# A change to a kernel

A Trainium2 kernel in Tile for eight cores. Each change is traced through the code before it is run; then its result is given, and at the end why.

## The inputs

From the reference program:

~~~python
kernel_name = 'mk_seq_postln_d1_jaxref_r8_20844c'
_drawn_inputs = setup_float32
def setup_float32(seed: int=0):
    np.random.seed(seed)
    _w = jnp.asarray
    def _L0_attn_setup():
        import jax, jax.numpy as jnp
        import numpy as np
        HEADS = 16
        SEGS = 8
        def _rotate_half(x):
            x1, x2 = jnp.split(x, 2, axis=-1)
            return jnp.concatenate([-x2, x1], axis=-1)
        def _split_heads(t, h):
            b, n, dim = t.shape
            d = dim // h
            return t.reshape(b, n, h, d).transpose(0, 2, 1, 3).reshape(b * h, n, d)
        def _merge_heads(t, b, h):
            c, n, d = t.shape
            return t.reshape(b, h, n, d).transpose(0, 2, 1, 3).reshape(b, n, h * d)
        key = jax.random.key(0)
        ks = jax.random.split(key, 5)
        b, n, dim = (2, 512, 128)
        x = jax.random.normal(ks[0], (b, n, dim), dtype=jnp.float32)
        w = lambda k: jax.random.normal(k, (dim, dim), dtype=jnp.float32) * 0.02
        return {'x': x, 'Wq': w(ks[1]), 'Wkv': w(ks[2]), 'Wo': w(ks[3]), 'bo': jnp.zeros((dim,), jnp.float32), 'Wo0': w(ks[4]), 'bo0': jnp.zeros((dim,), jnp.float32)}
    _L0_attn_in = _L0_attn_setup()
    def _L0_ffn_setup():
        import jax, jax.numpy as jnp
        import numpy as np
        B, S, H, F, E = (4, 256, 128, 512, 8)
        key = jax.random.key(0)
        ks = jax.random.split(key, 8)
        s = 1.0 / np.sqrt(H)
        sf = 1.0 / np.sqrt(F)
        return {'x': jax.random.normal(ks[0], (B, S, H), jnp.float32), 'wr': jax.random.uniform(ks[1], (H, E), jnp.float32, -s, s), 'br': jax.random.uniform(ks[2], (E,), jnp.float32, -s, s), 'w1': jax.random.uniform(ks[3], (E, H, F), jnp.float32, -s, s), 'b1': jax.random.uniform(ks[4], (E, F), jnp.float32, -s, s), 'w2': jax.random.uniform(ks[5], (E, F, H), jnp.float32, -sf, sf), 'b2': jax.random.uniform(ks[6], (E, H), jnp.float32, -sf, sf)}
    _L0_ffn_in = _L0_ffn_setup()
    _d = {'L0_attn_x': _L0_attn_in['x'], 'L0_attn_Wq': _L0_attn_in['Wq'], 'L0_attn_Wkv': _L0_attn_in['Wkv'], 'L0_attn_Wo': _L0_attn_in['Wo'], 'L0_attn_bo': _L0_attn_in['bo'], 'L0_attn_Wo0': _L0_attn_in['Wo0'], 'L0_attn_bo0': _L0_attn_in['bo0'], 'L0_ffn_wr': _L0_ffn_in['wr'], 'L0_ffn_br': _L0_ffn_in['br'], 'L0_ffn_w1': _L0_ffn_in['w1'], 'L0_ffn_b1': _L0_ffn_in['b1'], 'L0_ffn_w2': _L0_ffn_in['w2'], 'L0_ffn_b2': _L0_ffn_in['b2']}
    _x0 = _d['L0_attn_x']
    _d['L0_attn_x'] = jax.random.normal(jax.random.fold_in(jax.random.key(0), 1), (32, 256, 128), dtype=_x0.dtype)
    del _x0
    return _d
def setup_float32(seed=0):
    import zlib
    import numpy as np
    out = dict(_drawn_inputs(seed))
    spreads = {'L0_attn_bo': (0.0, 0.1), 'L0_attn_bo0': (0.0, 0.1)}
    factors = {'L0_attn_Wq': 8.0,
     'L0_attn_Wkv': 2.697,
     'L0_attn_Wo': 2.929,
     'L0_attn_Wo0': 5.347,
     'L0_ffn_b1': 3.136}
    for name, (base, spread) in spreads.items():
        noise = np.random.default_rng([zlib.crc32(name.encode()), seed]).standard_normal(out[name].shape)
        drawn = base * np.exp(spread * noise) if base else spread * noise
        out[name] = jnp.asarray(drawn.astype(out[name].dtype))
    for name, factor in factors.items():
        out[name] = (out[name] * factor).astype(out[name].dtype)
    return out
def setup_inputs():
    return {k: jnp.asarray(v).astype(jnp.bfloat16) for k, v in setup_float32(0).items()}
~~~

## The kernel

This version passes the check below.

~~~python
import ml_dtypes
import numpy as np
import concourse.bass as bass
from concourse import mybir
from concourse.libnrt import ArmIdentity, get_dma_mask_from_physical
BF = mybir.dt.bfloat16
F16 = mybir.dt.float16
F32 = mybir.dt.float32
U16 = mybir.dt.uint16
A = mybir.AluOpType
F = mybir.ActivationFunctionType
X = mybir.AxisListType.X
def input_shard_spec():
    return {"L0_attn_x": (("core_a", "core_b", "hbm"), None, None)}
def _consts():
    n, d = 256, 8
    inv = (1.0 / np.float32(10000.0) ** (np.arange(0, d, 2, dtype=np.float32) / d)).astype(np.float32)
    fr = np.arange(n, dtype=np.float32)[:, None] * inv[None, :]
    rot = np.concatenate([fr, fr], -1)
    cos, sin = np.cos(rot), np.sin(rot)
    sgn = np.where(np.arange(d) < d // 2, -1.0, 1.0)
    p = np.arange(128)
    cosT = cos[:, p % 8].T
    sinT = (sin * sgn[None, :])[:, p % 8].T
    ident = np.eye(128)
    ltri = (p[:, None] < p[None, :]) * 1.0
    k = p % 32
    q = np.arange(512) % 32
    m = np.arange(128)
    mkl = np.where(k[:, None] > 0, m[None, :] % 64 == 32 + k[:, None], m[None, :] < 32) * 1.0
    mkr = np.where(k[:, None] > 0, q[None, :] < k[:, None], np.arange(512)[None, :] < 128) * -1e30
    sel = np.zeros((128, 128))
    sel[0, :16] = 1
    sel[1, 16:] = 1
    eb = np.broadcast_to(np.tile(np.arange(8), 4)[None], (128, 32))
    cen = np.eye(128) - 1.0 / 128
    b = np.concatenate([cosT, sinT, mkl, mkr, ltri, sel, eb, cen], 1).astype(ml_dtypes.bfloat16)
    rm = np.stack([((p % 32) // 8 == r) * 1.0 for r in range(4)], 1)
    slot = np.concatenate([np.broadcast_to(p[:, None], (128, 1)), -np.broadcast_to(p[:, None], (128, 7))], 1)
    row0 = np.stack([(p > 0) * 1.0, (p == 0) * 1.0], 1)
    f = np.concatenate([rm, np.broadcast_to(np.arange(8.0)[None], (128, 8)), slot, row0], 1).astype(np.float32)
    io = np.concatenate([np.broadcast_to(np.arange(1024.0)[None], (128, 1024)), ident], 1).astype(np.float16)
    return b, f, io, np.repeat(rm, 256, 1).astype(ml_dtypes.bfloat16)
def kernel(tc, ins, outs):
    nc = tc.nc
    V, S, G, P = nc.vector, nc.scalar, nc.gpsimd, nc.tensor
    ET = mybir.EngineType
    out = outs[0]
    cb, cf, cio, crm = _consts()
    cb_d = nc.inline_tensor(cb, name="cb")
    cf_d = nc.inline_tensor(cf, name="cf")
    crm_d = nc.inline_tensor(crm, name="crm")
    cio_d = nc.inline_tensor(cio, name="cio")
    x = ins["L0_attn_x"]
    with (
        nc.allow_low_precision(reason="bf16 operands"),
        tc.sbuf_pool(name="w", bufs=1) as wp,
        tc.sbuf_pool(name="r", bufs=2) as rp,
        tc.sbuf_pool(name="slow", bufs=1) as ctx_sl,
        tc.psum_pool(name="ps", bufs=2) as psS,
        tc.psum_pool(name="pb", bufs=4) as psB,
    ):
        def bank(nm="bk", dt=F32, w=512):
            return psB.tile([128, w], dt, name=nm, tag="bk")
        def bank2(nm="b2"):
            return psS.tile([128, 2, 512], F32, name=nm, tag="b2")
        xs = wp.tile([128, 4, 2, 128], BF, name="xs")
        xf = x[:, :, :].rearrange("b (p c) d -> p b c d", c=2)
        cst = wp.tile([128, 1568], BF, name="cst")
        cstf = wp.tile([128, 22], F32, name="cstf")
        io16 = wp.tile([128, 1152], F16, name="io16")
        rmk = wp.tile([128, 1024], BF, name="rmk")
        wst = wp.tile([128, 2, 128], BF, name="wst")
        wr = wp.tile([128, 8], BF, name="wr")
        br = wp.tile([128, 8], BF, name="br")
        wo = wp.tile([128, 2, 136], BF, name="wo")
        bias2 = wp.tile([128, 136], BF, name="bias2")
        V.memset(bias2[:], 0.0)
        w1 = wp.tile([128, 8, 512], BF, name="w1")
        w2 = wp.tile([128, 8, 4, 128], BF, name="w2")
        w1r = wp.tile([128, 8, 512], BF, name="w1r")
        b2 = wp.tile([128, 8, 128], BF, name="b2")
        b2n = wp.tile([8, 128], BF, name="b2n")
        nc.sync.dma_start(out=xs[:, 0, :, :], in_=xf[:, 0, :, :])
        nc.sync.dma_start(out=wst[:, 0, :], in_=ins["L0_attn_Wkv"][:, :])
        nc.sync.dma_start(out=cst[:, 0:512], in_=cb_d[:, 0:512])
        nc.sync.dma_start(out=wst[:, 1, :], in_=ins["L0_attn_Wq"][:, :])
        nc.sync.dma_start(out=cstf[:], in_=cf_d[:, :])
        nc.sync.dma_start(out=xs[:, 1:4, :, :], in_=xf[:, 1:4, :, :])
        nc.sync.dma_start(out=rmk[:], in_=crm_d[:, :])
        nc.sync.dma_start(out=cst[:, 512:1568], in_=cb_d[:, 512:1568])
        nc.sync.dma_start(out=wo[:, 0, 0:128], in_=ins["L0_attn_Wo0"][:, :])
        nc.sync.dma_start(out=wo[:, 1, 0:128], in_=ins["L0_attn_Wo"][:, :])
        nc.sync.dma_start(out=wr[:], in_=ins["L0_ffn_wr"][:, :])
        nc.sync.dma_start(out=bias2[0:1, 0:128], in_=ins["L0_attn_bo0"][:].unsqueeze(0))
        nc.sync.dma_start(out=bias2[1:2, 0:128], in_=ins["L0_attn_bo"][:].unsqueeze(0))
        nc.sync.dma_start(out=br[:], in_=ins["L0_ffn_br"][:].unsqueeze(0).broadcast_to([128, 8]))
        nc.sync.dma_start(out=io16[:], in_=cio_d[:, :])
        for h in range(2):
            q = slice(4 * h, 4 * h + 4)
            nc.sync.dma_start(out=w1[1:128, q, :], in_=ins["L0_ffn_w1"][q, 1:128, :].rearrange("e h f -> h e f"))
            nc.sync.dma_start(out=w1[0:1, q, :], in_=ins["L0_ffn_b1"][q, :].unsqueeze(0))
            nc.sync.dma_start(out=w1r[1:128, q, :], in_=ins["L0_ffn_w1"][q, 0:1, :].rearrange("o h f -> h o f").broadcast_to([127, 4, 512]))
        for h in range(2):
            nc.sync.dma_start(
                out=w2[:, 4 * h : 4 * h + 4, :, :].rearrange("p e k d -> p (e k) d"),
                in_=ins["L0_ffn_w2"][4 * h : 4 * h + 4].rearrange("e (k p) d -> p (e k) d", p=128),
            )
        nc.sync.dma_start(out=b2[:], in_=ins["L0_ffn_b2"][:, :].unsqueeze(0).broadcast_to([128, 8, 128]))
        nc.sync.dma_start(out=b2n[:], in_=ins["L0_ffn_b2"][:, :])
        identt = wp.tile([128, 128], BF, name="identt")
        ident = identt[:]
        cs = cst[:, 0:512]
        mkl = cst[:, 512:640]
        mkr = cst[:, 640:1152]
        ltri = cst[:, 1152:1280]
        sel = cst[:, 1280:1408]
        ebase = cst[:, 1408:1440]
        cen = cst[:, 1440:1568]
        rmask = rmk[:].rearrange("p (r t) -> p r t", r=4)
        iota8 = cstf[:, 4:12]
        slotid = cstf[:, 12:20]
        keep0, one0 = cstf[:, 20:21], cstf[:, 21:22]
        iota = io16[:, 0:1024]
        ident16 = io16[:, 1024:1152]
        ones = wp.tile([128, 512], BF, name="ones")
        wkq = wp.tile([128, 2, 2, 128], BF, name="wkq")
        mhalf = wp.tile([128, 4], F32, name="mhalf")
        kT = wp.tile([128, 32 + 1024], BF, name="kT")
        vt = [wp.tile([128, 4, 16, 2, 9], BF, name=f"v{i}") for i in range(2)]
        oTs = [wp.tile([128, 256], BF, name=f"oT{i}") for i in range(2)]
        oT0s = [wp.tile([128, 256], BF, name=f"oTz{i}") for i in range(2)]
        iwr = wp.tile([128, 136], BF, name="iwr")
        qm = wp.tile([128, 4, 1024], BF, name="qm")
        x1b = wp.tile([128, 8, 128], BF, name="x1b")
        xT = wp.tile([128, 1024], BF, name="xT")
        scores = wp.tile([128, 8, 8], F32, name="scores")
        rda = wp.tile([128, 4, 32], F32, name="rda")
        mine = [wp.tile([128, 256], BF, name=f"mine{g}") for g in range(4)]
        every = [wp.tile([128, 8, 256], BF, name=f"every{g}") for g in range(4)]
        def warm(n):
            wt = bank("wt")
            for i in range(n):
                P.matmul(wt[:], lhsT=ones[:, 0:128], rhs=ones[:], start=True, stop=True)
        def setup_start():
            V.memset(ones[:], 1.0)
            G.memset(ident, 0.0)
            G.affine_select(ident, ident, pattern=[[-1, 128]], compare_op=A.not_equal, fill=1.0, base=0, channel_multiplier=1)
            S.activation(mhalf[0:1, 0:1], ones[0:1, 0:1], F.Exp)
            warm(4)
            G.memset(kT[:, 0:32], 0.0)
            G.memset(mhalf[:], -0.5)
        def setup_v():
            for i in range(2):
                G.memset(vt[i][:], 0.0)
                for w in range(2):
                    G.memset(vt[i][64 * w : 64 * w + 64, :, :, w, 8:9], 1.0)
                G.memset(oTs[i][:, 0:32], 0.0)
                G.memset(oT0s[i][:, 32:256], 0.0)
            G.memset(w1r[0:1, :, :].rearrange("p e f -> p (e f)").bitcast(F32), 0.0)
        def setup_w(i, eng):
            src = wst[:, i, :].rearrange("p (r j s d) -> p j r s d", r=4, j=4, s=2)
            dst = wkq[:, i, :, :].rearrange("p t (j r s d) -> p t j r s d", j=4, r=4, s=2)
            for s_ in range(2):
                eng.tensor_copy(dst[:, 0, :, :, s_, :], src[:, :, :, s_, :])
                eng.tensor_copy(dst[:, 1, :, :, s_, :], src[:, :, :, 1 - s_, :])
        rw = {}
        def setup_router():
            tps = bank("tps", BF, 1024)
            for i in range(2):
                P.transpose(tps[:, i * 128 : (i + 1) * 128], wo[:, i, 0:128], ident)
            P.transpose(tps[:, 256:258], bias2[0:2, 0:128], identt[0:2, 0:2])
            woT = wp.tile([128, 258], BF, name="woT")
            S.copy(woT[:], tps[:, 0:258])
            rps = bank("rps")
            rw["rps"], rw["woT"] = rps, woT
            P.matmul(rps[:, 24:32], lhsT=cen, rhs=wr[:], start=True, stop=True)
            S.copy(iwr[:, 128:136], rps[:, 24:32])
        def setup_router2():
            rps, woT = rw["rps"], rw["woT"]
            wrc = iwr[:, 128:136]
            for i in range(2):
                P.matmul(rps[:, i * 8 : i * 8 + 8], lhsT=woT[:, i * 128 : (i + 1) * 128], rhs=wrc, start=True, stop=True)
            P.matmul(rps[0:2, 16:24], lhsT=woT[:, 256:258], rhs=wrc, start=True, stop=True)
            S.copy(wo[:, :, 128:136], rps[:, 0:16].rearrange("p (i e) -> p i e", i=2))
            S.copy(bias2[0:2, 128:136], rps[0:2, 16:24])
        def a1(b):
            t0 = b * 256
            tp = bank("tp", BF, 1024)
            for c in range(2):
                P.transpose(tp[:, c * 128 : c * 128 + 128], xs[:, b, c, :], ident)
            S.copy(xT[:, t0 : t0 + 256].rearrange("p (t c) -> p c t", c=2), tp[:, 0:256].rearrange("p (c t) -> p c t", c=2))
        def proj(b, i):
            pp = bank("pp")
            for u in range(2):
                P.matmul(pp[:, u * 256 : u * 256 + 256], lhsT=wkq[:, i, u, :], rhs=xT[:, b * 256 : b * 256 + 256], start=True, stop=True)
            return pp
        def rope_m(pp, nm):
            kk = rp.tile([128, 512], BF, name=nm)
            V.tensor_tensor(kk[:], pp[:], cs, A.mult)
            return kk
        def rope_k(b, kk, eng=V):
            t0 = b * 256
            eng.tensor_tensor(kT[:, 32 + t0 : 32 + t0 + 256], kk[:, 0:256], kk[:, 256:512], A.add)
        def rope_q(b, qq):
            qr = rp.tile([128, 256], BF, name="qr")
            V.tensor_tensor(qr[:], qq[:, 0:256], qq[:, 256:512], A.add)
            return qr
        def qmask(b, qr):
            t0 = b * 256
            V.tensor_tensor(qm[:, :, t0 : t0 + 256], qr[:].unsqueeze(1).broadcast_to([128, 4, 256]), rmask, A.mult)
        def vtrans(b):
            t0 = b * 256
            vps = bank("vps", BF, 1024)
            for pr in range(4):
                for w in range(2):
                    base = t0 + 128 * w + 32 * pr
                    P.transpose(vps[64 * w : 64 * w + 64, pr * 128 : pr * 128 + 128], kT[:, base : base + 64], ident)
            for w in range(2):
                S.copy(
                    vt[b % 2][64 * w : 64 * w + 64, :, :, w, 0:8],
                    vps[64 * w : 64 * w + 64, 0:512].rearrange("p (a h d) -> p a h d", a=4, h=16),
                )
        def score_mask():
            sps = [bank2("sp") for _ in range(2)]
            for j in range(4):
                P.matmul(sps[j // 2][:, j % 2, :], lhsT=mkl[32 * j : 32 * j + 32, :], rhs=mkr[32 * j : 32 * j + 32, :], start=True, stop=False)
            return sps
        def score_mm(b, sps):
            t0 = b * 256
            for pr in range(4):
                for w in range(2):
                    s = 4 * w + pr
                    for j in range(4):
                        P.matmul(
                            sps[j // 2][64 * w : 64 * w + 64, j % 2, pr * 128 : pr * 128 + 128],
                            lhsT=kT[32 * j : 32 * j + 32, t0 + 32 * s : t0 + 32 * s + 64],
                            rhs=qm[32 * j : 32 * j + 32, :, t0 + 32 * s : t0 + 32 * s + 32],
                            start=False, stop=(pr == 3),
                        )
        def scores_exp(b, sps=None):
            sps = sps or score_mask()
            score_mm(b, sps)
            pt = rp.tile([128, 4, 4, 128], BF, name="pt")
            for jh in range(2):
                S.activation(
                    pt[:, 2 * jh : 2 * jh + 2, :, :].rearrange("p j a q -> p (j a q)"),
                    sps[jh][:].rearrange("p a b -> p (a b)"), F.Exp, scale=float(8.0 ** -0.5),
                )
            return pt
        def pv(b, pt):
            ov = bank("ov")
            v = vt[b % 2]
            for j in range(4):
                for pr in range(4):
                    for r in range(4):
                        P.matmul(
                            ov[32 * r : 32 * r + 32, (pr * 4 + j) * 18 : (pr * 4 + j) * 18 + 18],
                            lhsT=pt[:, j, pr, 32 * r : 32 * r + 32],
                            rhs=v[:, pr, 4 * j + r, :, :].rearrange("p w e -> p (w e)"),
                            start=True, stop=True,
                        )
            return ov
        def norm_rd(b, ov):
            o = ov[:, 0:288].rearrange("p (a w e) -> p w a e", w=2, e=9)
            V.reciprocal(rda[:, b, :].rearrange("p (w a) -> p w a", w=2), o[:, :, :, 8])
        def norm_on(b, ov):
            on = rp.tile([128, 2, 16, 8], BF, name="on")
            o = ov[:, 0:288].rearrange("p (a w e) -> p w a e", w=2, e=9)
            rd = rda[:, b, :].rearrange("p (w a) -> p w a", w=2)
            V.tensor_tensor(on[:], o[:, :, :, 0:8], rd.unsqueeze(3).broadcast_to([128, 2, 16, 8]), A.mult)
            return on
        def norm_t(b, on):
            onf = on[:].rearrange("p w a d -> p (w a d)")
            V.transpose(oTs[b % 2][:, 32:256], onf[:, 32:256])
            V.transpose(oT0s[b % 2][:, 0:32], onf[:, 0:32])
        def zproj(b):
            t0 = b * 256
            oT, oT0 = oTs[b % 2], oT0s[b % 2]
            zb = bank("zb")
            for c in range(2):
                z = zb[:, c * 136 : c * 136 + 136]
                P.matmul(z, lhsT=xT[:, t0 + c : t0 + 256 : 2], rhs=iwr[:], start=True, stop=False)
                P.matmul(z, lhsT=sel, rhs=bias2[:], start=False, stop=False)
                P.matmul(z, lhsT=oT0[:, c:256:2], rhs=wo[:, 0, :], start=False, stop=False)
                P.matmul(z, lhsT=oT[:, c:256:2], rhs=wo[:, 1, :], start=False, stop=True)
            return zb
        def ln1_stats(b, zb):
            st = rp.tile([128, 2, 6], F32, name="st")
            mv = rp.tile([128, 2, 2], F32, name="mv")
            for c in range(2):
                V.bn_stats(st[:, c, :], zb[:, c * 136 : c * 136 + 128])
            for c in range(2):
                V.bn_aggr(mv[:, c, :], st[:, c, :])
            rstd = rp.tile([128, 2], F32, name="rstd")
            V.tensor_scalar(rstd[:], mv[:, :, 1], 1e-5, None, A.add)
            G.tensor_tensor(rstd[:], rstd[:], mhalf[:, 0:2], A.pow)
            return mv, rstd
        def ln1_out(b, zb, mv, rstd):
            z3 = zb[:, 0:272].rearrange("p (c n) -> p c n", c=2)
            for c in range(2):
                V.scalar_tensor_tensor(scores[:, 2 * b + c, :], z3[:, c, 128:136], rstd[:, c : c + 1], br[:], A.mult, A.add)
            nb = rp.tile([128, 2], F32, name="nb")
            V.scalar_tensor_tensor(nb[:], mv[:, :, 0], -1.0, rstd[:], A.mult, A.mult)
            for c in range(2):
                S.activation(x1b[:, 2 * b + c, :], z3[:, c, 0:128], F.Identity, scale=rstd[:, c : c + 1], bias=nb[:, c : c + 1])
        def route(g, fill=iter(())):
            sc = scores[:, 4 * g : 4 * g + 4, :]
            mx = rp.tile([128, 4], F32, name="mx")
            V.tensor_reduce(mx[:], sc, X, A.max)
            next(fill, None)
            ne = rp.tile([128, 4, 8], F32, name="ne")
            V.tensor_tensor(ne[:], sc, mx[:].unsqueeze(2).broadcast_to([128, 4, 8]), A.is_lt)
            next(fill, None)
            V.scalar_tensor_tensor(ne[:], ne[:], 8.0, iota8.unsqueeze(1).broadcast_to([128, 4, 8]), A.mult, A.add)
            next(fill, None)
            eid = rp.tile([128, 4], F32, name="eid")
            V.tensor_reduce(eid[:], ne[:], X, A.min)
            next(fill, None)
            oh = rp.tile([128, 4, 8], BF, name="oh")
            V.tensor_tensor(oh[:], ne[:], eid[:].unsqueeze(2).broadcast_to([128, 4, 8]), A.is_equal)
            return oh, eid
        def rank_mm(oh):
            rk = bank("rk")
            P.matmul(rk[:, 0:32], lhsT=ones[:, 0:128], rhs=ebase, start=True, stop=False)
            P.matmul(rk[:, 0:32], lhsT=ltri, rhs=oh[:].rearrange("p c e -> p (c e)"), start=False, stop=False)
            for c in range(3):
                P.matmul(rk[:, 8 * c + 8 : 32], lhsT=ones[:, 0:128], rhs=oh[:, c, :].unsqueeze(1).broadcast_to([128, 3 - c, 8]), start=False, stop=(c == 2))
            return rk
        def norm_steps(b, ov):
            on = norm_on(b, ov)
            yield
            onf = on[:].rearrange("p w a d -> p (w a d)")
            V.transpose(oTs[b % 2][:, 32:256], onf[:, 32:256])
            yield
            V.transpose(oT0s[b % 2][:, 0:32], onf[:, 0:32])
        def rank_pos(rk, oh):
            ps_ = rp.tile([128, 4, 8], F32, name="ps_")
            V.tensor_tensor(ps_[:], rk[:, 0:32].rearrange("p (c e) -> p c e", c=4), oh[:], A.mult)
            pos = rp.tile([128, 4], F32, name="pos")
            V.tensor_reduce(pos[:], ps_[:], X, A.add)
            return pos
        def rank_rest(g, pos, eid):
            pos16 = rp.tile([128, 4], F16, name="pos16")
            V.tensor_copy(pos16[:], pos[:])
            V.scalar_tensor_tensor(eid[:], eid[:], -128.0, pos[:], A.mult, A.add)
            V.tensor_scalar(okay[:, 128 + 4 * g : 132 + 4 * g], eid[:], 127.5, None, A.is_lt)
            return pos16
        okay = wp.tile([128, 136], BF, name="okay")
        clip = wp.tile([128, 128], F32, name="clip")
        flag = wp.tile([1, 1], mybir.dt.int32, name="flag")
        def check_range():
            rf = rda[:].rearrange("p b a -> p (b a)")
            G.tensor_scalar(clip[:], rf, 1e-25, 1e18, A.max, A.min)
            V.tensor_tensor(okay[:, 0:128], clip[:], rf, A.is_equal)
        def flag_mm():
            fp = bank("fp")
            P.matmul(fp[0:1, 0:136], lhsT=ones[:, 0:1], rhs=okay[:], start=True, stop=True)
            return fp
        def set_flag(fp):
            lo = wp.tile([1, 1], F32, name="lo")
            V.tensor_reduce(lo[:], fp[0:1, 0:136], X, A.min)
            V.tensor_scalar(flag[:], lo[:], 127.5, None, A.is_lt)
        def load_flag():
            return nc.values_load(
                flag[0:1, 0:1], engines=[ET.PE, ET.Activation, ET.DVE, ET.Pool, ET.SP],
                min_val=0, max_val=1, skip_runtime_bounds_check_because="0 or 1",
            )
        def slow_attention(b):
            t0 = b * 256
            sx = sl.tile([128, 2, 512], F32, name="sx")
            pt = rp.tile([128, 4, 4, 128], BF, name="pt")
            vtrans(b)
            sps = score_mask()
            score_mm(b, sps)
            for jh in range(2):
                sp = sps[jh]
                V.tensor_copy(sx[:].rearrange("p a q -> p (a q)"), sp[:].rearrange("p a q -> p (a q)"))
                for jj in range(2):
                    for pr in range(4):
                        tq = bank("tq")
                        P.transpose(tq[:, 0:128], sx[:, jj, pr * 128 : pr * 128 + 128], ident32[:])
                        mx = sl.tile([128, 2], F32, name="smx")
                        V.tensor_reduce(mx[:], tq[:, 0:128].rearrange("p (w k) -> p w k", w=2), X, A.max)
                        V.tensor_scalar(mx[:], mx[:], -float(8.0 ** -0.5), None, A.mult)
                        pe = sl.tile([128, 128], BF, name="pe")
                        for w in range(2):
                            S.activation(pe[:, 64 * w : 64 * w + 64], tq[:, 64 * w : 64 * w + 64], F.Exp, scale=float(8.0 ** -0.5), bias=mx[:, w : w + 1])
                        tb = bank("tb", BF, 1024)
                        P.transpose(tb[:, 0:128], pe[:], ident)
                        V.tensor_copy(pt[:, 2 * jh + jj, pr, :], tb[:, 0:128])
            ov = pv(b, pt)
            norm_rd(b, ov)
            norm_t(b, norm_on(b, ov))
            zb = zproj(b)
            ln1_out(b, zb, *ln1_stats(b, zb))
        def slow_moe(g):
            oh, eid = route(g)
            eidb = sl.tile([128, 4], BF, name="eidb")
            V.tensor_copy(eidb[:], eid[:])
            eb = bank("eb")
            tp = bank("tpx", BF, 1024)
            for c in range(4):
                P.matmul(eb[:, c * 128 : c * 128 + 128], lhsT=eidb[:, c : c + 1].broadcast_to([128, 128]), rhs=ident, start=True, stop=True)
                P.transpose(tp[:, c * 128 : c * 128 + 128], x1b[:, 4 * g + c, :], ident)
            ebs = sl.tile([128, 512], BF, name="ebs")
            V.tensor_copy(ebs[:], eb[:])
            x1T = sl.tile([128, 512], BF, name="x1T")
            S.activation(x1T[:], tp[:, 0:512], F.Identity, scale=keep0, bias=one0)
            ohT = sl.tile([8, 512], BF, name="ohT")
            V.tensor_scalar(ohT[:], ebs[0:8, :], slotid[0:8, 0:1], None, A.is_equal)
            mk = sl.tile([128, 8, 512], BF, name="mk")
            xm = sl.tile([128, 8, 512], BF, name="xm")
            for e in range(8):
                V.tensor_scalar(mk[:, e, :], ebs[:], float(e), None, A.is_equal)
                V.tensor_tensor(xm[:, e, :], x1T[:], mk[:, e, :], A.mult)
            gl = sl.tile([128, 4, 512], BF, name="gl")
            for k in range(4):
                hp = bank("hq")
                for e in range(8):
                    P.matmul(hp[:], lhsT=w1[:, e, k * 128 : k * 128 + 128], rhs=xm[:, e, :], start=(e == 0), stop=(e == 7))
                S.activation(gl[:, k, :], hp[:], F.Gelu)
            yT = sl.tile([128, 512], BF, name="yT")
            for e in range(8):
                yp = bank("yq")
                for k in range(4):
                    P.matmul(yp[:], lhsT=w2[:, e, k, :], rhs=gl[:, k, :], start=(k == 0), stop=(k == 3))
                if e == 0:
                    V.tensor_copy(yT[:], yp[:])
                else:
                    V.copy_predicated(yT[:], mk[:, e, :].bitcast(U16), yp[:])
            for c in range(4):
                z = bank("zq")
                P.matmul(z[:, 0:128], lhsT=ident, rhs=x1b[:, 4 * g + c, :], start=True, stop=False)
                P.matmul(z[:, 0:128], lhsT=yT[:, c * 128 : c * 128 + 128], rhs=ident, start=False, stop=False)
                P.matmul(z[:, 0:128], lhsT=ohT[:, c * 128 : c * 128 + 128], rhs=b2n[:], start=False, stop=True)
                st = sl.tile([128, 6], F32, name="sst")
                mv = sl.tile([128, 2], F32, name="smv")
                V.bn_stats(st[:], z[:, 0:128])
                V.bn_aggr(mv[:], st[:])
                rstd = sl.tile([128, 1], F32, name="srs")
                V.tensor_scalar(rstd[:], mv[:, 1:2], 1e-5, None, A.add)
                G.tensor_tensor(rstd[:], rstd[:], mhalf[:, 0:1], A.pow)
                V.tensor_scalar(mine[2 * g + c // 2][:, (c % 2) * 128 : (c % 2) * 128 + 128], z[:, 0:128], mv[:, 0:1], rstd[:], A.subtract, A.mult)
        ident32 = wp.tile([128, 128], F32, name="ident32")
        sl = ctx_sl
        def slow_path():
            V.tensor_copy(ident32[:], ident)
            for b in range(4):
                slow_attention(b)
            for g in range(2):
                slow_moe(g)
        def pmat(pos, pm, hh=None):
            lo, n = (0, 1024) if hh is None else (512 * hh, 512)
            for c in range(4):
                V.tensor_scalar(pm[:, c, lo : lo + n], iota[:, lo : lo + n], pos[:, c : c + 1], None, A.is_equal)
        def pos_bcast(pos16):
            pb = bank("pb")
            for c in range(4):
                P.matmul(pb[:, c * 128 : c * 128 + 128], lhsT=pos16[:, c : c + 1].broadcast_to([128, 128]), rhs=ident16, start=True, stop=True)
            pbs = rp.tile([128, 512], F16, name="pbs")
            S.activation(pbs[:], pb[:], F.Identity, bias=slotid[:, 1:2])
            return pbs
        def pmat_t(pbs, pmT, es):
            for e in es:
                V.tensor_scalar(pmT[:, e, :], pbs[:], 128.0 * e, None, A.is_equal)
                yield
        def run(steps):
            for _ in steps:
                pass
        def gather(g, pm, xg, hh):
            xp = bank("xp")
            for c in range(4):
                P.matmul(xp[:], lhsT=x1b[:, 4 * g + c, :], rhs=pm[:, c, hh * 512 : hh * 512 + 512], start=(c == 0), stop=(c == 3))
            S.activation(xg[:, hh * 512 : hh * 512 + 512], xp[:], F.Identity, scale=keep0, bias=one0)
        def fold_bias(e):
            G.tensor_tensor(w1[:, e, :], w1[:, e, :], w1r[:, e, :], A.subtract)
        def layer1(ep, xg, h):
            hp = bank2("hp")
            for ee in range(2):
                e = 2 * ep + ee
                for k in range(4):
                    P.matmul(hp[:, ee, k * 128 : k * 128 + 128], lhsT=w1[:, e, k * 128 : k * 128 + 128], rhs=xg[:, e * 128 : e * 128 + 128], start=True, stop=True)
            S.activation(h[:, 2 * ep : 2 * ep + 2, :, :].rearrange("p e k s -> p (e k s)"), hp[:].rearrange("p a b -> p (a b)"), F.Gelu)
        def layer2(eq, h):
            yp = bank("yp")
            for ee in range(4):
                e = 4 * eq + ee
                for k in range(4):
                    P.matmul(yp[:, ee * 128 : ee * 128 + 128], lhsT=h[:, e, k, :], rhs=w2[:, e, k, :], start=(k == 0), stop=(k == 3))
            return yp
        def layer2_out(eq, yp, ys):
            V.tensor_tensor(
                ys[:, 4 * eq : 4 * eq + 4, :].rearrange("p e d -> p (e d)"), yp[:],
                b2[:, 4 * eq : 4 * eq + 4, :].rearrange("p e d -> p (e d)"), A.add,
            )
        def scatter(g, bb, pmT, ys):
            st = rp.tile([128, 2, 6], F32, name="st2")
            mv = rp.tile([128, 2, 2], F32, name="mv2")
            z2 = []
            for c in range(2):
                cc = 2 * bb + c
                z = bank("z2")
                z2.append(z)
                P.matmul(z[:, 0:128], lhsT=ident, rhs=x1b[:, 4 * g + cc, :], start=True, stop=False)
                for e in range(8):
                    P.matmul(z[:, 0:128], lhsT=pmT[:, e, cc * 128 : cc * 128 + 128], rhs=ys[:, e, :], start=False, stop=(e == 7))
                V.bn_stats(st[:, c, :], z[:, 0:128])
            for c in range(2):
                V.bn_aggr(mv[:, c, :], st[:, c, :])
            rstd = rp.tile([128, 2], F32, name="rstd2")
            V.tensor_scalar(rstd[:], mv[:, :, 1], 1e-5, None, A.add)
            G.tensor_tensor(rstd[:], rstd[:], mhalf[:, 0:2], A.pow)
            return z2, mv, rstd
        def ln2_out(b, z2, mv, rstd):
            nb = rp.tile([128, 1], F32, name="nb2")
            V.scalar_tensor_tensor(nb[:], mv[:, 1, 0:1], -1.0, rstd[:, 1:2], A.mult, A.mult)
            S.activation(mine[b][:, 128:256], z2[1][:, 0:128], F.Identity, scale=rstd[:, 1:2], bias=nb[:])
            V.tensor_scalar(mine[b][:, 0:128], z2[0][:, 0:128], mv[:, 0, 0:1], rstd[:, 0:1], A.subtract, A.mult)
        of = out[:, :, :].rearrange("(r b) (p c) d -> b p r (c d)", r=8, c=2)
        scope = tc.collective(replica_groups=[list(range(8))], shared_outs=[e[:] for e in every], sems=4)
        def send(b):
            cc.remote_dma_broadcast_einops(every[b][:], mine[b][:], remote_sem=cc.sems[b], repeat="R p f -> S p R f")
            cc.wait_inc(cc.sems[b], 16, acquire=[every[b][:]])
            for q in range(2):
                nc.sync.dma_start(out=of[b][:, 4 * q : 4 * q + 4, :], in_=every[b][:, 4 * q : 4 * q + 4, :])
        arm_of = {ArmIdentity(k, n=128).logical: ArmIdentity(k, n=128) for k in range(128)}
        def route_of(arm):
            rank = arm.logical % 8
            chip = [arm_of[arm.logical - rank + r] for r in range(8)]
            return rank, chip[0], [get_dma_mask_from_physical(int(a), int(chip[0])) for a in chip]
        def send_rank0(bs):
            for arm in tc.SwitchCoreId([ET.Pool], n=128):
                rank, root, mask = route_of(arm)
                if rank == 0 and 0 in bs:
                    cc.wait_entry_barrier(synchronizes=[e[:] for e in every])
                for b in bs:
                    if rank:
                        cc.remote_dma(
                            every[b][:, rank, :], mine[b][:], remote_sem=cc.sems[b],
                            pid=root.pa.pnc, routing_id=root.pa.rid, dma_engine_mask=mask[rank],
                        )
                    else:
                        cc.wait_inc(cc.sems[b], sum(m.bit_count() for m in mask[1:]), acquire=[every[b][:]])
        def store_rank0():
            for arm in tc.SwitchCoreId([ET.SP], n=128):
                if arm.logical % 8 == 0:
                    for g in range(2):
                        for b in (2 * g, 2 * g + 1):
                            nc.sync.dma_start(out=of[b][:, 0, :], in_=mine[b][:])
                        for b in (2 * g, 2 * g + 1):
                            nc.sync.dma_start(out=of[b][:, 1:8, :], in_=every[b][:, 1:8, :])
        pts, zs, mvs = {}, {}, {}
        def z_stats(b):
            zs[b] = zproj(b)
            mvs[b] = ln1_stats(b, zs[b])
        with scope as cc, tc.manual_schedule(engines={ET.PE, ET.Activation, ET.DVE, ET.Pool}):
            setup_start()
            a1(0)
            setup_w(0, V)
            setup_w(1, G)
            G.tensor_copy(iwr[:, 0:128], ident)
            setup_v()
            pk = proj(0, 0)
            kk = rope_m(pk, "kk")
            pq = proj(0, 1)
            rope_k(0, kk)
            qq = rope_m(pq, "qq")
            a1(1)
            a1(2)
            a1(3)
            qr = rope_q(0, qq)
            pk = proj(1, 0)
            vtrans(0)
            pq = proj(1, 1)
            qmask(0, qr)
            pts[0] = scores_exp(0)
            kk = rope_m(pk, "kk")
            rope_k(1, kk)
            setup_router()
            qq = rope_m(pq, "qq")
            vtrans(1)
            qr = rope_q(1, qq)
            qmask(1, qr)
            pk = proj(2, 0)
            ov = pv(0, pts[0])
            pts[1] = scores_exp(1)
            setup_router2()
            for b in range(2):
                norm_rd(b, ov)
                kk = rope_m(pk, "kk")
                rope_k(b + 2, kk, G)
                if b:
                    fold_bias(0)
                    fold_bias(1)
                on = norm_on(b, ov)
                norm_t(b, on)
                pq = proj(b + 2, 1)
                if b:
                    ln1_out(b - 1, zs[b - 1], *mvs[b - 1])
                zs[b] = zproj(b)
                qq = rope_m(pq, "qq")
                vtrans(b + 2)
                qr = rope_q(b + 2, qq)
                ov = pv(b + 1, pts[b + 1])
                if b == 0:
                    qmask(b + 2, qr)
                    mvs[b] = ln1_stats(b, zs[b])
                    pk = proj(3, 0)
                    pts[b + 2] = scores_exp(b + 2)
            mvs[1] = ln1_stats(1, zs[1])
            qmask(3, qr)
            fold_bias(2)
            fold_bias(3)
            norm_rd(2, ov)
            ln1_out(1, zs[1], *mvs[1])
            pts[3] = scores_exp(3)
            S.activation(mhalf[0:1, 2:3], ones[0:1, 0:1], F.Gelu)
            warm(2)
            oh0, eid0 = route(0, norm_steps(2, ov))
            rk0 = rank_mm(oh0)
            zs[2] = zproj(2)
            pos0 = rank_pos(rk0, oh0)
            pm0 = rp.tile([128, 4, 1024], BF, name="pm")
            xg0 = rp.tile([128, 1024], BF, name="xg")
            h0 = rp.tile([128, 8, 4, 128], BF, name="h")
            ys0 = rp.tile([128, 8, 128], BF, name="ys")
            pmT0 = rp.tile([128, 8, 512], BF, name="pmT")
            pmat(pos0, pm0, 0)
            gather(0, pm0, xg0, 0)
            mvs[2] = ln1_stats(2, zs[2])
            for e in range(4, 8):
                fold_bias(e)
            ov = pv(3, pts[3])
            pmat(pos0, pm0, 1)
            layer1(0, xg0, h0)
            gather(0, pm0, xg0, 1)
            norm_rd(3, ov)
            run(norm_steps(3, ov))
            layer1(1, xg0, h0)
            ln1_out(2, zs[2], *mvs[2])
            zs[3] = zproj(3)
            pos160 = rank_rest(0, pos0, eid0)
            pbs0 = pos_bcast(pos160)
            layer1(2, xg0, h0)
            mvs[3] = ln1_stats(3, zs[3])
            run(pmat_t(pbs0, pmT0, range(0, 3)))
            layer1(3, xg0, h0)
            ln1_out(3, zs[3], *mvs[3])
            yp = layer2(0, h0)
            oh1, eid1 = route(1, pmat_t(pbs0, pmT0, range(3, 7)))
            check_range()
            rk1 = rank_mm(oh1)
            layer2_out(0, yp, ys0)
            pos1 = rank_pos(rk1, oh1)
            pm1 = rp.tile([128, 4, 1024], BF, name="pm")
            xg1 = rp.tile([128, 1024], BF, name="xg")
            h1 = rp.tile([128, 8, 4, 128], BF, name="h")
            ys1 = rp.tile([128, 8, 128], BF, name="ys")
            pmT1 = rp.tile([128, 8, 512], BF, name="pmT")
            yp = layer2(1, h0)
            pmat(pos1, pm1, 0)
            pos161 = rank_rest(1, pos1, eid1)
            gather(1, pm1, xg1, 0)
            fp = flag_mm()
            pmat(pos1, pm1, 1)
            set_flag(fp)
            layer1(0, xg1, h1)
            gather(1, pm1, xg1, 1)
            layer2_out(1, yp, ys0)
            run(pmat_t(pbs0, pmT0, range(7, 8)))
            with tc.If(load_flag() != 0, preferred_fallthrough_block=False) as unsafe:
                slow_path()
                send_rank0([0, 1, 2, 3])
                store_rank0()
            with unsafe.Else():
                layer1(1, xg1, h1)
                pbs1 = pos_bcast(pos161)
                ln0 = scatter(0, 0, pmT0, ys0)
                layer1(2, xg1, h1)
                ln1 = scatter(0, 1, pmT0, ys0)
                ln2_out(0, *ln0)
                send_rank0([0])
                layer1(3, xg1, h1)
                yp = layer2(0, h1)
                ln2_out(1, *ln1)
                send_rank0([1])
                run(pmat_t(pbs1, pmT1, range(8)))
                layer2_out(0, yp, ys1)
                yp = layer2(1, h1)
                layer2_out(1, yp, ys1)
                ln0 = scatter(1, 0, pmT1, ys1)
                ln1 = scatter(1, 1, pmT1, ys1)
                ln2_out(2, *ln0)
                ln2_out(3, *ln1)
                send_rank0([2, 3])
                store_rank0()
~~~

## The check

Each version is built for the chip and then run in the instruction-level simulator with its race detector on. The run must end, and the outputs must be finite and agree with the reference within bounds. A version can fail by a data race, a semaphore race, a deadlock, NaN or inf, wrong values, a read of memory that it has not written, or a refusal by the build. The simulator fills memory that was never written with NaN and refuses most reads of bytes that still belong to an earlier tile. Tile gives a tile its slot at its first write; tiles of one tag take their slots in the order in which the code first writes them, while other ready work may be reordered; a deadlock over slots is found when the kernel is built.

## Change 1, to the kernel above

~~~diff
--- before.py
+++ after.py
@@ -293,8 +293,7 @@
             for c in range(2):
                 V.bn_aggr(mv[:, c, :], st[:, c, :])
             rstd = rp.tile([128, 2], F32, name="rstd")
-            V.tensor_scalar(rstd[:], mv[:, :, 1], 1e-5, None, A.add)
-            G.tensor_tensor(rstd[:], rstd[:], mhalf[:, 0:2], A.pow)
+            G.tensor_scalar(rstd[:], mv[:, :, 1], 1e-5, -0.5, A.add, A.pow)
             return mv, rstd
         def ln1_out(b, zb, mv, rstd):
             z3 = zb[:, 0:272].rearrange("p (c n) -> p c n", c=2)
@@ -509,8 +508,7 @@
             for c in range(2):
                 V.bn_aggr(mv[:, c, :], st[:, c, :])
             rstd = rp.tile([128, 2], F32, name="rstd2")
-            V.tensor_scalar(rstd[:], mv[:, :, 1], 1e-5, None, A.add)
-            G.tensor_tensor(rstd[:], rstd[:], mhalf[:, 0:2], A.pow)
+            G.tensor_scalar(rstd[:], mv[:, :, 1], 1e-5, -0.5, A.add, A.pow)
             return z2, mv, rstd
         def ln2_out(b, z2, mv, rstd):
             nb = rp.tile([128, 1], F32, name="nb2")
~~~

### Trace

1. Hunk one, in `ln1_stats`: the pair `V.tensor_scalar(rstd[:], mv[:, :, 1], 1e-5, None, A.add)` and `G.tensor_tensor(rstd[:], rstd[:], mhalf[:, 0:2], A.pow)` becomes one `G.tensor_scalar(rstd[:], mv[:, :, 1], 1e-5, -0.5, A.add, A.pow)`. It touches `mv` (tag `mv`, [128,2,2] F32), `rstd` (tag `rstd`, [128,2] F32) and the Pool queue. Hunk two, in `scatter`: the same replacement on `mv2` and `rstd2`. No PSUM bank, semaphore or loop bound is altered.

2. Operand memory. `mv` comes from `rp.tile([128, 2, 2], F32, name="mv")`, and `rp` is `tc.sbuf_pool(name="r", bufs=2)`, so it is SBUF; `rstd` is from the same pool. The Trainium skill's PSUM page bars GpSimd from PSUM, and neither operand is there: the PSUM reads stay in `V.bn_stats(st[:, c, :], zb[...])`. No illegal memory arises.

3. Shapes. `mv[:, :, 1]` is [128, 2] with an element step of 2 (8 bytes) along the partition, starting at element 1; `rstd[:]` is [128, 2] unit step. Counts agree, 2 and 2. The start offset is 4 bytes, a multiple of the F32 size. This closes on the shapes.

4. Does Pool take a two-op `tensor_scalar` with immediates? `check_range` already has `G.tensor_scalar(clip[:], rf, 1e-25, 1e18, A.max, A.min)`, which is Pool, F32, SBUF, two immediates and two ops in the same argument positions. Pow on Pool occurs in the removed line, `A.pow` in `G.tensor_tensor`. The remaining question is whether pow as the second op of a tensor_scalar is refused on Pool. The Trainium skill does not say; no printed line combines them. Both halves are shown to exist on the engine separately, so a refusal has no printed support.

5. Values. Old: (var + 1e-5) rounded to F32, then raised to mhalf = -0.5. New: op0 gives var + 1e-5, op1 raises that result to -0.5. Operand order is in0 op scalar, so the base is var + 1e-5 and the exponent -0.5, not the reverse. For var = 1 this gives about 0.999995. Variance is nonnegative, so the base is at least 1e-5 and the result at most about 316: finite. Both immediates are fp32, and -0.5 is exact.

6. Dependencies. The first trip, b = 0: `V.bn_aggr(mv[:, c, :], ...)` for c = 0, 1 writes mv, then Pool reads mv[:, :, 1]. Previously Vector itself read mv; now it is a Vector-to-Pool edge. Is it waited for? Tile tracks accesses per tile and emits the semaphores, and this region is under `tc.manual_schedule`, which fixes order on the engines; the earlier code had the same kind of edge, Vector-written rstd read by Pool, so cross-engine waits are generated here. Consumers `V.scalar_tensor_tensor(scores..., rstd...)` and the `S.activation` already waited on Pool.

7. Slot reuse of `mv`, bufs=2. b = 2 takes the slot of b = 0. Readers of the first mv are now the Pool op and `V.scalar_tensor_tensor(nb[:], mv[:, :, 0], ...)` in `ln1_out(0)`. The latter consumes rstd, so it follows Pool's read of mv; `ln1_out(0)` is issued in trip b = 1, before `ln1_stats(2)`. The release is satisfied in program order. `rstd` is now first written by Pool rather than Vector: b = 2's first write waits for the readers in `ln1_out(0)`, Vector and Activation, both issued earlier. The last trip, b = 3, waits on `ln1_out(1)`, issued before `route(0, ...)`. No cycle forms.

8. Pool queue neighbours. In trip b = 1 Pool holds `rope_k(3, kk, G)`, `fold_bias(0)`, `fold_bias(1)`; then `mvs[1]`'s op, then fold_bias(2), (3). The new op occupies exactly the old pow's place in the Pool stream, and one Vector op vanishes, so no queue gets a new inversion. Pool-to-Pool: mhalf is no longer read here.

9. `scatter` in the Else arm: two live sets, ln0 and ln1, in two slots; scatter(1,0) follows `ln2_out(0)`, and scatter(1,1) follows `ln2_out(1, *ln1)`. Pool's `send_rank0([0])` lies after both first scatters, so the pow order relative to the sends is unchanged.

10. `mhalf` remains used: `slow_moe` reads `mhalf[:, 0:1]`, and `S.activation(mhalf[0:1, 2:3], ...)` writes column 2, outside that. Nothing reads unwritten bytes.

11. Forecast: a pass. The riskiest new access is Pool's read of `mv[:, :, 1]` after Vector's `bn_aggr`, closed by Tile's tracked dependency on `mv`; the residual risk is a build refusal of add-then-pow on Pool, which no printed line supports.

Verdict before the run: it passes the check (chance of passing: 88 in 100).

### Result

The version was refused by the build.

~~~text
AssertionError: tensor_scalar on nc.gpsimd: op0=add and op1=pow must each be one of bypass, add, subtract, mult, max, min, is_equal, is_gt, is_ge, is_le, is_lt, the Pool engine's TENSOR_SCALAR op set (neuron-cc: NCC_IXCG966 "Instruction engine check failed (Pool)"; a bit-vector op pair is a Vector-engine-only form there, NCC_IBIR766). not_equal and the bit-vector ops run on nc.vector.tensor_scalar; divide, pow, mod and abs_max on neither engine's tensor_scalar
~~~

## Trying a fix

The message refuses a `tensor_scalar` on `nc.gpsimd` with op0=add and op1=pow: Pool's set for it holds add, max and min but not pow, and pow is on neither engine's `tensor_scalar`. The change wrote that pair in `ln1_stats` and again in `scatter`. Step 4 raised the question and let it pass: `check_range` uses only max and min, and the removed pow was a `tensor_tensor`, another instruction. The slip stands at both places; `slow_moe` keeps its pow in `G.tensor_tensor`. A repair must take pow out of `tensor_scalar` and still leave the calculation on Pool without the Vector add. So `G.tensor_scalar` keeps the add, and `G.tensor_tensor` with `mhalf[:, 0:2]`, the form that passed before, raises the sum to -0.5.

~~~diff
--- before.py
+++ after.py
@@ -294,5 +294,6 @@
                 V.bn_aggr(mv[:, c, :], st[:, c, :])
             rstd = rp.tile([128, 2], F32, name="rstd")
-            G.tensor_scalar(rstd[:], mv[:, :, 1], 1e-5, -0.5, A.add, A.pow)
+            G.tensor_scalar(rstd[:], mv[:, :, 1], 1e-5, None, A.add)
+            G.tensor_tensor(rstd[:], rstd[:], mhalf[:, 0:2], A.pow)
             return mv, rstd
         def ln1_out(b, zb, mv, rstd):
@@ -509,5 +510,6 @@
                 V.bn_aggr(mv[:, c, :], st[:, c, :])
             rstd = rp.tile([128, 2], F32, name="rstd2")
-            G.tensor_scalar(rstd[:], mv[:, :, 1], 1e-5, -0.5, A.add, A.pow)
+            G.tensor_scalar(rstd[:], mv[:, :, 1], 1e-5, None, A.add)
+            G.tensor_tensor(rstd[:], rstd[:], mhalf[:, 0:2], A.pow)
             return z2, mv, rstd
         def ln2_out(b, z2, mv, rstd):
~~~

Add is in the listed Pool set, and the pow is again the instruction that passed, so the refusal should go. Both Pool operations use partitions 0 to 127 with the same split over the cores, so each core reads only its own sums. Values are the earlier ones, and no tile is added. The new risk is a refusal of the one-op Pool form, or a slot or order fault behind the build error; both look small. Chance of passing: 95 in 100.

The patched version passed the check.

The run confirms that the build accepts the patched lines and that the check passes; the patched version was not run on a chip. The patch cures the fault and adds no order beyond what the values need. It keeps the calculation on Pool without the Vector add, but gives up the fusion: Pool now runs two instructions per call. Both places were mended in one run: the build accepts both, but no run shows that either alone would have been refused.

## Why change 1 failed

The rule comes from the build's message: each op of a Pool `tensor_scalar` must belong to that instruction's own set. Before the change these lines kept to it, since the add was a Vector `tensor_scalar` and the power a Pool `tensor_tensor`. `ln1_stats` is called before `scatter`, so its line is likely the one refused; the message names no line.

On a chip. The build refuses this version, so no program exists and nothing reaches a chip.

The trace in hindsight. Step 4 reached the right place and closed it wrongly. It asked whether pow as second op is refused on Pool, then answered "Both halves are shown to exist on the engine separately, so a refusal has no printed support."

The lines it cited do not cover the case. That op sets are shared between the two instruction forms was assumed.

The code gave a hint to the contrary: each power uses a separate Pool `tensor_tensor` whose exponent is read from columns of a tile, `mhalf`, filled with -0.5, where a scalar exponent would have been simpler. The hint is no proof, but it left the combination untested. Step 11 named the refusal as the residual risk and gave it too little weight.

Steps 5 to 8 reason about a program that was never built. The patched version keeps the Vector-to-Pool edge on `mv` that steps 6 and 7 follow, and it passed; but it still reads `mhalf` for the power, unlike the program of step 8.

To carry over. When a `tensor_scalar` is written, fused or not, check each op against the set of that instruction on that engine. Pow accepted in a Pool `tensor_tensor` does not make it legal in a `tensor_scalar`, and by the message moving the instruction to Vector would not help.
